# A change to a kernel

A Trainium2 kernel in raw Bass. Each change is traced through the code before it is run; then its result is given, and at the end why.

## The inputs

The reference program's inputs, by name, type and shape:

~~~text
x: float32 [256, 512]
src: int32 [4096]
dst: int32 [4096]
edge_weight: float32 [4096]
L0_gnn_weight: float32 [512, 512]
L0_gnn_bias: float32 [512]
L1_gnn_ln_gamma: float32 [512]
L1_gnn_ln_beta: float32 [512]
L1_gnn_cheb_W: float32 [5, 512, 512]
L1_gnn_cheb_b: float32 [512]
L1_gnn_lin_W: float32 [512, 512]
L1_gnn_lin_b: float32 [512]
~~~

## The kernel

This version passes the check below.

~~~python
from contextlib import ExitStack
import numpy as np
import concourse.bass as bass
import concourse.mybir as mybir
F32 = mybir.dt.float32
F32R = mybir.dt.float32r
BF16 = mybir.dt.bfloat16
I32 = mybir.dt.int32
ALU = mybir.AluOpType
ACT = mybir.ActivationFunctionType
P = 128
N = 256
NH = N // P
E = 4096
EC = E // P
D = 512
DC = D // P
K = 5
EPS = 1e-5
GRP = 8
NG = EC // GRP
LOW_BY_ACT = [0]
NW = 1 + K + 1
LIN = NW - 1
W_SLOT = [0, 1, 0, 2, 1, 3, 0]
RAW = 2
PIECE = 2
PC = DC // PIECE
def build(nc, x, edges, edge_w, w0, wt, cols, rows, out):
    ctx = ExitStack()
    with ctx:
        def sb(name, shape, dt, where=ctx):
            return where.enter_context(nc.sbuf_tensor(name, shape, dt))
        def sem(name):
            return ctx.enter_context(nc.semaphore(name))
        x_sb = sb("x_sb", [P, NH, D], F32)
        x1 = sb("x1", [P, NH, D], F32)
        u = sb("u", [P, NH, D], F32)
        row_bias = sb("row_bias", [P, 3, D], F32)
        col_gb = sb("col_gb", [P, 2, DC], F32)
        t32 = sb("t32", [P, DC, N], F32)
        t_hi = sb("t_hi", [P, DC, N], F32R)
        t_lo = sb("t_lo", [P, DC, N], F32R)
        raw = sb("raw", [P, RAW, DC, D], F32)
        w_hi = [sb(f"w_hi{i}", [P, DC, D], F32R) for i in range(2)]
        w_lo = [sb(f"w_lo{i}", [P, DC, D], F32R) for i in range(2)]
        sup_hi = sb("sup_hi", [P, NH, D], F32R)
        sup_lo = sb("sup_lo", [P, NH, D], F32R)
        adj = sb("adj", [P, NH, N], F32R)
        iota_i = sb("iota_i", [P, N], I32)
        iota = sb("iota", [P, N], BF16)
        eye = sb("eye", [P, P + N], F32)
        ones = sb("ones", [P, P], F32)
        ones_r = sb("ones_r", [P, 2], F32R)
        half_neg = sb("half_neg", [P, NH], F32)
        ed_i = sb("ed_i", [P, 2, EC], I32)
        ed_f = sb("ed_f", [P, 2, EC], F32)
        ew = sb("ew", [P, EC], F32)
        ew_hi = sb("ew_hi", [P, EC], F32R)
        ew_lo = sb("ew_lo", [P, EC], F32)
        x_sum = sb("x_sum", [P, NH], F32)
        x_nmean = sb("x_nmean", [P, NH], F32)
        x_sq = sb("x_sq", [P, NH], F32)
        scratch = sb("scratch", [P, D], F32)
        stats = sb("stats", [P, 2, NH, 6], F32)
        mv = sb("mv", [P, 2, NH, 2], F32)
        ve = sb("ve", [P, 2, NH], F32)
        rs = sb("rs", [P, 2, NH], F32)
        eps1 = sb("eps1", [P, NH], F32)
        deg0 = sb("deg0", [P, NH], F32)
        dn = sb("dn", [P, NH], F32)
        sup_scale = sb("sup_scale", [P, NH], F32)
        degw = sb("degw", [P, NH], F32)
        deg_not = sb("deg_not", [P, NH], F32)
        deg_safe = sb("deg_safe", [P, NH], F32)
        dpow = sb("dpow", [P, NH], F32)
        dinv = sb("dinv", [P, NH], F32)
        dinv_m2 = sb("dinv_m2", [P, NH], F32)
        edge_mem = ExitStack()
        onehot = sb("onehot", [P, EC, 2, N], BF16, edge_mem)
        wdst_r = sb("wdst_r", [P, EC, 2, N], F32R, edge_mem)
        src_r = sb("src_r", [P, 2, GRP, N], F32R, edge_mem)
        edge_mem.close()
        w_hi += [sb(f"w_hi{i}", [P, DC, D], F32R) for i in (2, 3)]
        w_lo += [sb(f"w_lo{i}", [P, DC, D], F32R) for i in (2, 3)]
        a_lo = sb("a_lo", [P, NH, N], F32)
        aw = sb("aw", [P, NH, N], F32)
        diag = sb("diag", [P, NH, P], F32)
        p32 = sb("p32", [P, NH, N], F32)
        p_hi = sb("p_hi", [P, NH, N], F32R)
        p_lo = sb("p_lo", [P, NH, N], F32R)
        b32 = sb("b32", [P, K, NH, D], F32)
        b_hi = [sb(f"b_hi{i}", [P, NH, D], F32R) for i in range(2)]
        b_lo = [sb(f"b_lo{i}", [P, NH, D], F32R) for i in range(2)]
        act_out = sb("act_out", [P, NH, D], F32)
        leaky = sb("leaky", [P, NH, D], F32)
        res = sb("res", [P, NH, D], F32)
        bank = [ctx.enter_context(nc.psum_tensor(f"bank{i}", [P, D], F32)) for i in range(8)]
        pair_a, pair_b, pair_c, pair_d = (bank[2 * i:2 * i + 2] for i in range(4))
        count_ps, agg_ps = pair_a, pair_a
        t_ps = pair_b
        sup_ps, aw_ps = pair_c, pair_d
        deg_ps, bc_ps = pair_a[0], pair_c[0]
        z_ps = {4: pair_a, 3: pair_b, 2: pair_d, 1: pair_c, 0: pair_a}
        lin_ps = pair_b
        in_edges, in_ew, in_cols, in_rows = (sem(n) for n in ("in_edges", "in_ew", "in_cols", "in_rows"))
        in_x = [sem(f"in_x{i}") for i in range(NH)]
        in_w = [sem(f"in_w{i}") for i in range(RAW)]
        out_done = sem("out_done")
        iota_made, iota_cast, eye_clear, eye_made, ones_made, onesr_made, half_made = (sem(n) for n in (
            "iota_made", "iota_cast", "eye_clear", "eye_made", "ones_made", "onesr_made", "half_made"))
        edges_cast, ew_hi_made, ew_ready = sem("edges_cast"), sem("ew_hi_made"), sem("ew_ready")
        onehots = sem("onehots")
        wdst_hi, wdst_lo, wdst_lo_act = sem("wdst_hi"), sem("wdst_lo"), sem("wdst_lo_act")
        srcs = sem("srcs")
        srcs_used = sem("srcs_used")
        stats_made, mv_made, u_made, ve_made, rs_made, eps1_made = (sem(n) for n in (
            "stats_made", "mv_made", "u_made", "ve_made", "rs_made", "eps1_made"))
        xb_made = sem("xb_made")
        sum_made, mean_made, sq_made = sem("sum_made"), sem("mean_made"), sem("sq_made")
        u1_made = sem("u1_made")
        whi_made, wlo_made = sem("whi_made"), sem("wlo_made")
        turned, thi_made, tlo_made = sem("turned"), sem("thi_made"), sem("tlo_made")
        counted, adj_made, deg_done, deg_copied, dn_made, sscale_made = (sem(n) for n in (
            "counted", "adj_made", "deg_done", "deg_copied", "dn_made", "sscale_made"))
        sup_done, suphi_made, suplo_made, agg_done, x1_made, x1b_made = (sem(n) for n in (
            "sup_done", "suphi_made", "suplo_made", "agg_done", "x1_made", "x1b_made"))
        xn_made, xturned, t32_made, xhi_made, xlo_made = (sem(n) for n in (
            "xn_made", "xturned", "t32_made", "xhi_made", "xlo_made"))
        aw_done, alo_made, aw_made, guard1, guard2, dpow_made, dinv_made, dinv2_made = (sem(n) for n in (
            "aw_done", "alo_made", "aw_made", "guard1", "guard2", "dpow_made", "dinv_made", "dinv2_made"))
        diag_made, bc_done, p32_made, phi_made, plo_made = (sem(n) for n in (
            "diag_made", "bc_done", "p32_made", "phi_made", "plo_made"))
        z_done = sem("z_done")
        y_done = sem("y_done")
        b32_made, bhi_made, blo_made = sem("b32_made"), sem("bhi_made"), sem("blo_made")
        b2c_made, lin_done, xl_made, g_made, leaky_made, res_made = (sem(n) for n in (
            "b2c_made", "lin_done", "xl_made", "g_made", "leaky_made", "res_made"))
        block = ctx.enter_context(nc.Block())
        @block.sync
        def _(sp):
            sp.dma_start(ed_i[:], edges).then_inc(in_edges, 16)
            for h in range(NH):
                sp.dma_start(x_sb[:, h], x[h * P:(h + 1) * P, :]).then_inc(in_x[h], 16)
            sp.dma_start(ew[:], edge_w).then_inc(in_ew, 16)
            for s in range(NW):
                src = w0 if s == 0 else wt[s - 1]
                if s >= RAW:
                    sp.wait_ge(whi_made, PIECE * (s - RAW + 1))
                    sp.wait_ge(wlo_made, PIECE * (s - RAW + 1))
                sp.dma_start(raw[:, s % RAW], src.rearrange("(c p) f -> p c f", p=P)).then_inc(in_w[s % RAW], 16)
                if s == 0:
                    sp.dma_start(row_bias[:], rows).then_inc(in_rows, 16)
                    sp.dma_start(col_gb[:], cols).then_inc(in_cols, 16)
            for h in range(NH):
                sp.wait_ge(res_made, h + 1)
                sp.dma_start(out[h * P:(h + 1) * P, :], res[:, h]).then_inc(out_done, 16)
            sp.wait_ge(out_done, 16 * NH)
        @block.gpsimd
        def _(pool):
            nc.gpsimd.iota(iota_i[:], pattern=[[1, N]], base=0, channel_multiplier=0).then_inc(iota_made, 1)
            nc.gpsimd.memset(eye[:], 0.0).then_inc(eye_clear, 1)
            nc.gpsimd.memset(half_neg[:], -0.5).then_inc(half_made, 1)
            pool.wait_ge(eye_clear, 1)
            nc.gpsimd.affine_select(out=eye[:], in_=eye[:], compare_op=ALU.not_equal, fill=1.0, base=P,
                                    pattern=[[-1, P + N]], channel_multiplier=1).then_inc(eye_made, 1)
            nc.gpsimd.memset(ones[:], 1.0).then_inc(ones_made, 1)
            pool.wait_ge(half_made, 1)
            pool.wait_ge(ve_made, 1)
            nc.gpsimd.tensor_tensor(rs[:, 0], ve[:, 0], half_neg[:], ALU.pow).then_inc(rs_made, 1)
            pool.wait_ge(deg_copied, 1)
            nc.gpsimd.tensor_tensor(dn[:], deg0[:], half_neg[:], ALU.pow).then_inc(dn_made, 1)
            pool.wait_ge(rs_made, 1)
            pool.wait_ge(dn_made, 1)
            nc.gpsimd.tensor_tensor(sup_scale[:], dn[:], rs[:, 0], ALU.mult).then_inc(sscale_made, 1)
            pool.wait_ge(ve_made, 2)
            nc.gpsimd.tensor_tensor(rs[:, 1], ve[:, 1], half_neg[:], ALU.pow).then_inc(rs_made, 1)
            pool.wait_ge(guard2, 1)
            nc.gpsimd.tensor_tensor(dpow[:], deg_safe[:], half_neg[:], ALU.pow).then_inc(dpow_made, 1)
        @block.scalar
        def _(act):
            def high(s):
                slot = W_SLOT[s]
                act.wait_ge(in_w[s % RAW], 16 * (s // RAW + 1))
                if s == 2:
                    act.wait_ge(sup_done, NH)
                elif slot >= 2:
                    act.wait_ge(aw_done, NH)
                elif s == 4:
                    act.wait_ge(y_done, NH)
                elif s == 6:
                    act.wait_ge(z_done, 1)
                for p in range(PIECE):
                    part = slice(p * PC, (p + 1) * PC)
                    nc.scalar.activation(w_hi[slot][:, part], raw[:, s % RAW, part], ACT.Copy).then_inc(whi_made, 1)
            def wdst(g, part):
                scale, made = ((ew_hi[:].bitcast(F32), wdst_hi), (ew_lo[:], wdst_lo_act))[part]
                act.wait_ge(ew_ready, 1)
                for c in range(g * GRP, (g + 1) * GRP):
                    act.wait_ge(onehots, c + 1)
                    last = nc.scalar.activation(wdst_r[:, c, part], onehot[:, c, 1], ACT.Copy,
                                                scale=scale[:, c:c + 1])
                    if part == 0:
                        last.then_inc(made, 1)
                if part == 1:
                    last.then_inc(made, 1)
            def src_group(g):
                act.wait_ge(onehots, GRP * (g + 1))
                if g >= 2:
                    act.wait_ge(srcs_used, g - 1)
                nc.scalar.activation(src_r[:, g % 2], onehot[:, g * GRP:(g + 1) * GRP, 0], ACT.Copy).then_inc(srcs, 1)
            for h in range(NH):
                act.wait_ge(in_x[h], 16)
                nc.scalar.activation(scratch[:], x_sb[:, h], ACT.Copy, accum_out=x_sum[:, h:h + 1]).then_inc(sum_made, 1)
                act.wait_ge(sum_made, h + 1)
            for h in range(NH):
                act.wait_ge(mean_made, h + 1)
                nc.scalar.activation(u[:, h], x_sb[:, h], ACT.Relu, bias=x_nmean[:, h:h + 1]).then_inc(u_made, 1)
            high(0)
            for h in range(NH):
                nc.scalar.activation(scratch[:], x_sb[:, h], ACT.Square, bias=x_nmean[:, h:h + 1],
                                     accum_out=x_sq[:, h:h + 1]).then_inc(sq_made, 1)
                act.wait_ge(sq_made, h + 1)
            for i in range(2):
                act.wait_ge(turned, NH)
                nc.scalar.activation(t_hi[:, 2 * i:2 * i + 2], t_ps[i][:].rearrange("p (c n) -> p c n", c=2),
                                     ACT.Copy).then_inc(thi_made, 1)
            wdst(0, 0)
            src_group(0)
            wdst(0, 1)
            act.wait_ge(deg_done, 1)
            nc.scalar.activation(deg0[:], deg_ps[:, 0:2 * NH].rearrange("p (h t) -> p h t", t=2)[:, :, 0],
                                 ACT.Copy).then_inc(deg_copied, 1)
            for h in range(NH):
                act.wait_ge(sscale_made, 1)
                act.wait_ge(sup_done, h + 1)
                nc.scalar.activation(sup_hi[:, h], sup_ps[h][:], ACT.Copy,
                                     scale=sup_scale[:, h:h + 1]).then_inc(suphi_made, 1)
            wdst(1, 0)
            src_group(1)
            high(1)
            wdst(2, 0)
            act.wait_ge(in_cols, 16)
            act.wait_ge(xturned, NH)
            for c in range(DC):
                nc.scalar.activation(t32[:, c], t_ps[c // 2][:, (c % 2) * N:(c % 2 + 1) * N], ACT.Identity,
                                     scale=col_gb[:, 0, c:c + 1], bias=col_gb[:, 1, c:c + 1]).then_inc(t32_made, 1)
            def b_copy(i, k):
                for h in range(NH):
                    act.wait_ge(y_done, NH * i + h + 1)
                    nc.scalar.activation(b32[:, k, h], z_ps[k][h][:], ACT.Copy).then_inc(b32_made, 1)
            src_group(2)
            src_group(3)
            high(2)
            wdst(3, 0)
            b_copy(0, 4)
            for h in range(NH):
                act.wait_ge(aw_done, h + 1)
                nc.scalar.activation(a_lo[:, h], aw_ps[h][:, N:2 * N], ACT.Copy).then_inc(alo_made, 1)
            high(3)
            act.wait_ge(p32_made, NH)
            nc.scalar.activation(p_hi[:], p32[:], ACT.Copy).then_inc(phi_made, 1)
            high(4)
            b_copy(1, 3)
            high(5)
            high(6)
        @block.vector
        def _(dve):
            nc.vector.memset(ones_r[:].bitcast(F32), 1.0).then_inc(onesr_made, 1)
            dve.wait_ge(iota_made, 1)
            nc.vector.tensor_copy(iota[:], iota_i[:]).then_inc(iota_cast, 1)
            dve.wait_ge(in_edges, 16)
            nc.vector.tensor_copy(ed_f[:], ed_i[:]).then_inc(edges_cast, 1)
            dve.wait_ge(edges_cast, 1)
            dve.wait_ge(iota_cast, 1)
            def onehot_chunks(first, count):
                for j in range(count):
                    for side in (0, 1):
                        made = nc.vector.tensor_scalar(onehot[:, first + j, side], iota[:],
                                                       ed_f[:, side, bass.ds(first + j, 1)], None, ALU.is_equal)
                    made.then_inc(onehots, 1)
            def wdst_low(g):
                chunks = slice(g * GRP, (g + 1) * GRP)
                dve.wait_ge(ew_ready, 1)
                dve.wait_ge(onehots, (g + 1) * GRP)
                nc.vector.tensor_tensor(wdst_r[:, chunks, 1], onehot[:, chunks, 1],
                                        ew_lo[:, chunks].unsqueeze(2).broadcast_to([P, GRP, N]),
                                        ALU.mult).then_inc(wdst_lo, 1)
            def low(s, p):
                part = slice(p * PC, (p + 1) * PC)
                slot = W_SLOT[s]
                dve.wait_ge(whi_made, PIECE * s + p + 1)
                nc.vector.tensor_tensor(w_lo[slot][:, part], raw[:, s % RAW, part],
                                        w_hi[slot][:, part].bitcast(F32), ALU.subtract).then_inc(wlo_made, 1)
            onehot_chunks(0, GRP)
            dve.wait_ge(in_ew, 16)
            nc.vector.tensor_copy(ew_hi[:], ew[:]).then_inc(ew_hi_made, 1)
            dve.wait_ge(ew_hi_made, 1)
            nc.vector.tensor_tensor(ew_lo[:], ew[:], ew_hi[:].bitcast(F32), ALU.subtract).then_inc(ew_ready, 1)
            for h in range(NH):
                dve.wait_ge(sum_made, h + 1)
                nc.vector.tensor_scalar(x_nmean[:, h:h + 1], x_sum[:, h:h + 1], -1.0 / D, None,
                                        ALU.mult).then_inc(mean_made, 1)
            body = (EC - GRP) // 2
            with dve.Fori(0, 2) as i:
                onehot_chunks(i * body + GRP, body)
            dve.wait_ge(sq_made, NH)
            nc.vector.tensor_scalar(ve[:, 0], x_sq[:], 1.0 / D, EPS, ALU.mult, ALU.add).then_inc(ve_made, 1)
            for i in range(2):
                dve.wait_ge(thi_made, i + 1)
                nc.vector.tensor_tensor(t_lo[:, 2 * i:2 * i + 2], t_ps[i][:].rearrange("p (c n) -> p c n", c=2),
                                        t_hi[:, 2 * i:2 * i + 2].bitcast(F32), ALU.subtract).then_inc(tlo_made, 1)
            dve.wait_ge(eye_made, 1)
            for q in range(NH):
                dve.wait_ge(counted, 1)
                nc.vector.scalar_tensor_tensor(out=adj[:, q], in0=count_ps[q][:, 0:N], scalar=1.0,
                                               in1=eye[:, P - q * P:P - q * P + N], op0=ALU.min,
                                               op1=ALU.add).then_inc(adj_made, 1)
            low(0, 0)
            low(0, 1)
            dve.wait_ge(in_rows, 16)
            for h in range(NH):
                nc.vector.tensor_tensor(x_sb[:, h], x_sb[:, h], row_bias[:, 0], ALU.add).then_inc(xb_made, 1)
            for h in range(NH):
                dve.wait_ge(suphi_made, h + 1)
                nc.vector.scalar_tensor_tensor(out=sup_lo[:, h], in0=sup_ps[h][:], scalar=sup_scale[:, h:h + 1],
                                               in1=sup_hi[:, h].bitcast(F32), op0=ALU.mult,
                                               op1=ALU.subtract).then_inc(suplo_made, 1)
            wdst_low(1)
            for h in range(NH):
                dve.wait_ge(agg_done, h + 1)
                dve.wait_ge(dn_made, 1)
                dve.wait_ge(xb_made, h + 1)
                nc.vector.scalar_tensor_tensor(out=x1[:, h], in0=agg_ps[h][:], scalar=dn[:, h:h + 1],
                                               in1=x_sb[:, h], op0=ALU.mult, op1=ALU.add).then_inc(x1_made, 1)
            for h in range(NH):
                dve.wait_ge(x1_made, h + 1)
                nc.vector.bn_stats(stats[:, 0, h], x1[:, h]).then_inc(stats_made, 1)
            for h in range(NH):
                dve.wait_ge(stats_made, h + 1)
                nc.vector.bn_aggr(mv[:, 0, h], stats[:, 0, h]).then_inc(mv_made, 1)
            for h in range(NH):
                dve.wait_ge(mv_made, h + 1)
                nc.vector.tensor_scalar(u[:, h], x1[:, h], mv[:, 0, h, 0:1], 0.0,
                                        ALU.subtract, ALU.max).then_inc(u1_made, 1)
            nc.vector.tensor_scalar(eps1[:], mv[:, 0, :, 1], EPS, EPS, ALU.add, ALU.mult).then_inc(eps1_made, 1)
            for h in range(NH):
                dve.wait_ge(u1_made, h + 1)
                nc.vector.bn_stats(stats[:, 1, h], u[:, h]).then_inc(stats_made, 1)
            for h in range(NH):
                dve.wait_ge(stats_made, NH + h + 1)
                nc.vector.bn_aggr(mv[:, 1, h], stats[:, 1, h]).then_inc(mv_made, 1)
            dve.wait_ge(mv_made, 2 * NH)
            dve.wait_ge(eps1_made, 1)
            nc.vector.tensor_tensor(ve[:, 1], mv[:, 1, :, 1], eps1[:], ALU.add).then_inc(ve_made, 1)
            low(1, 0)
            for h in range(NH):
                dve.wait_ge(rs_made, 2)
                nc.vector.tensor_scalar(u[:, h], u[:, h], mv[:, 1, h, 0:1], rs[:, 1, h:h + 1],
                                        ALU.subtract, ALU.mult).then_inc(xn_made, 1)
            for c in range(0, DC, 2):
                dve.wait_ge(t32_made, c + 2)
                if c == 0:
                    dve.wait_ge(sup_done, NH)
                nc.vector.tensor_copy(t_hi[:, c:c + 2], t32[:, c:c + 2]).then_inc(xhi_made, 1)
                dve.wait_ge(xhi_made, c // 2 + 1)
                nc.vector.tensor_tensor(t_lo[:, c:c + 2], t32[:, c:c + 2], t_hi[:, c:c + 2].bitcast(F32),
                                        ALU.subtract).then_inc(xlo_made, 1)
            def b_split(i, k):
                hi, lo = b_hi[i % 2], b_lo[i % 2]
                if k < 3:
                    for h in range(NH):
                        dve.wait_ge(y_done, NH * i + h + 1)
                        nc.vector.tensor_tensor(b32[:, k, h], z_ps[k][h][:], b32[:, k + 2, h],
                                                ALU.subtract).then_inc(b32_made, 1)
                scale = 0.5 if k == 1 else 1.0
                for h in range(NH):
                    dve.wait_ge(b32_made, NH * i + h + 1)
                    nc.vector.tensor_scalar(hi[:, h], b32[:, k, h], scale, None, ALU.mult).then_inc(bhi_made, 1)
                for h in range(NH):
                    dve.wait_ge(bhi_made, NH * i + h + 1)
                    nc.vector.scalar_tensor_tensor(out=lo[:, h], in0=b32[:, k, h], scalar=scale,
                                                   in1=hi[:, h].bitcast(F32), op0=ALU.mult,
                                                   op1=ALU.subtract).then_inc(blo_made, 1)
            low(1, 1)
            wdst_low(2)
            low(2, 0)
            low(2, 1)
            wdst_low(3)
            for h in range(NH):
                nc.vector.tensor_tensor(x1[:, h], x1[:, h], row_bias[:, 2], ALU.add).then_inc(x1b_made, 1)
            for h in range(NH):
                dve.wait_ge(alo_made, h + 1)
                nc.vector.scalar_tensor_tensor(out=aw[:, h], in0=aw_ps[h][:, 0:N], scalar=1.0, in1=a_lo[:, h],
                                               op0=ALU.mult, op1=ALU.add,
                                               accum_out=degw[:, h:h + 1]).then_inc(aw_made, 1)
            dve.wait_ge(aw_made, NH)
            nc.vector.tensor_scalar(deg_not[:], degw[:], 0.0, None, ALU.is_le).then_inc(guard1, 1)
            dve.wait_ge(guard1, 1)
            nc.vector.scalar_tensor_tensor(out=deg_safe[:], in0=degw[:], scalar=0.0, in1=deg_not[:],
                                           op0=ALU.max, op1=ALU.add).then_inc(guard2, 1)
            dve.wait_ge(dpow_made, 1)
            nc.vector.scalar_tensor_tensor(out=dinv[:], in0=degw[:], scalar=0.0, in1=dpow[:],
                                           op0=ALU.is_gt, op1=ALU.mult).then_inc(dinv_made, 1)
            dve.wait_ge(dinv_made, 1)
            nc.vector.tensor_scalar(dinv_m2[:], dinv[:], -2.0, None, ALU.mult).then_inc(dinv2_made, 1)
            for h in range(NH):
                nc.vector.tensor_scalar(diag[:, h], eye[:, P:2 * P], dinv[:, h:h + 1], None,
                                        ALU.mult).then_inc(diag_made, 1)
            b_split(0, 4)
            low(3, 0)
            low(3, 1)
            dve.wait_ge(dinv2_made, 1)
            dve.wait_ge(bc_done, 1)
            for h in range(NH):
                nc.vector.scalar_tensor_tensor(out=p32[:, h], in0=aw[:, h], scalar=dinv_m2[:, h:h + 1],
                                               in1=bc_ps[:, 0:N], op0=ALU.mult, op1=ALU.mult).then_inc(p32_made, 1)
            dve.wait_ge(phi_made, 1)
            nc.vector.tensor_tensor(p_lo[:], p32[:], p_hi[:].bitcast(F32), ALU.subtract).then_inc(plo_made, 1)
            low(4, 0)
            low(4, 1)
            b_split(1, 3)
            low(5, 0)
            low(5, 1)
            b_split(2, 2)
            low(6, 0)
            low(6, 1)
            for h in range(NH):
                nc.vector.tensor_tensor(b32[:, 0, h], b32[:, 2, h], row_bias[:, 1],
                                        ALU.subtract).then_inc(b2c_made, 1)
            b_split(3, 1)
            xl = b32[:, 4]
            for h in range(NH):
                dve.wait_ge(lin_done, h + 1)
                dve.wait_ge(x1b_made, h + 1)
                nc.vector.tensor_tensor(xl[:, h], lin_ps[h][:], x1[:, h], ALU.add).then_inc(xl_made, 1)
            for h in range(NH):
                dve.wait_ge(y_done, NH * 4 + h + 1)
                dve.wait_ge(b2c_made, h + 1)
                nc.vector.tensor_tensor(act_out[:, h], z_ps[0][h][:], b32[:, 0, h],
                                        ALU.subtract).then_inc(g_made, 1)
                dve.wait_ge(g_made, h + 1)
                nc.vector.scalar_tensor_tensor(out=leaky[:, h], in0=act_out[:, h], scalar=0.01,
                                               in1=act_out[:, h], op0=ALU.mult, op1=ALU.max).then_inc(leaky_made, 1)
                dve.wait_ge(leaky_made, h + 1)
                dve.wait_ge(xl_made, h + 1)
                nc.vector.tensor_tensor(res[:, h], leaky[:, h], xl[:, h], ALU.add).then_inc(res_made, 1)
        @block.tensor
        def _(pe):
            def count_chunk(c, first, last):
                for q in range(NH):
                    mm = nc.tensor.matmul(count_ps[q][:, 0:N], onehot[:, c, 1, q * P:(q + 1) * P],
                                          onehot[:, c, 0], start=first, stop=last)
                return mm
            def count_group(g, first=False, last=False):
                for j in range(GRP):
                    pe.wait_ge(onehots, g * GRP + j + 1)
                    mm = count_chunk(g * GRP + j, first and j == 0, last and j == GRP - 1)
                return mm
            count_group(0, first=True)
            pe.wait_ge(eye_made, 1)
            for h in range(NH):
                pe.wait_ge(u_made, h + 1)
                for c in range(DC):
                    mm = nc.tensor.transpose(t_ps[c // 2][:, (c % 2) * N + h * P:(c % 2) * N + (h + 1) * P],
                                             u[:, h, c * P:(c + 1) * P], eye[:, P:2 * P])
                mm.then_inc(turned, 1)
            with pe.Fori(1, NG - 1) as g:
                count_group(g)
            def low_wait(s):
                pe.wait_ge(wlo_made, PIECE * (s + 1))
            def times_weight(ps, s, h, terms, first, last):
                slot = W_SLOT[s]
                for n, (a, w) in enumerate(terms):
                    for c in range(DC):
                        mm = nc.tensor.matmul(ps[h][:], (t_hi, t_lo)[a][:, c, h * P:(h + 1) * P],
                                              (w_hi, w_lo)[w][slot][:, c],
                                              start=first and n == 0 and c == 0,
                                              stop=last and n == len(terms) - 1 and c == DC - 1)
                return mm
            pe.wait_ge(thi_made, 2)
            pe.wait_ge(whi_made, PIECE)
            for h in range(NH):
                times_weight(sup_ps, 0, h, [(0, 0)], True, False)
            count_group(NG - 1, last=True).then_inc(counted, 1)
            pe.wait_ge(tlo_made, 2)
            for h in range(NH):
                times_weight(sup_ps, 0, h, [(1, 0)], False, False)
            pe.wait_ge(adj_made, NH)
            pe.wait_ge(onesr_made, 1)
            for h in range(NH):
                for q in range(NH):
                    mm = nc.tensor.matmul(deg_ps[:, 2 * h:2 * h + 2], adj[:, q, h * P:(h + 1) * P], ones_r[:],
                                          start=q == 0, stop=q == NH - 1)
            mm.then_inc(deg_done, 1)
            low_wait(0)
            for h in range(NH):
                times_weight(sup_ps, 0, h, [(0, 1)], False, True).then_inc(sup_done, 1)
            def weighted(g, chunks=range(GRP)):
                pe.wait_ge(srcs, g + 1)
                if g in LOW_BY_ACT:
                    pe.wait_ge(wdst_lo_act, LOW_BY_ACT.index(g) + 1)
                else:
                    pe.wait_ge(wdst_lo, g + 1 - sum(a < g for a in LOW_BY_ACT))
                for j in chunks:
                    c = g * GRP + j
                    pe.wait_ge(wdst_hi, c + 1)
                    for m in range(NH):
                        mm = nc.tensor.matmul(aw_ps[m][:], src_r[:, g % 2, j, m * P:(m + 1) * P],
                                              wdst_r[:, c].rearrange("p t n -> p (t n)"),
                                              start=c == 0, stop=c == EC - 1)
                        if c == EC - 1:
                            mm.then_inc(aw_done, 1)
                if j == GRP - 1 and c < EC - 1:
                    mm.then_inc(srcs_used, 1)
            weighted(0, range(GRP // 2))
            pe.wait_ge(deg_copied, 1)
            for h in range(NH):
                for part, made, tile in ((0, suphi_made, sup_hi), (1, suplo_made, sup_lo)):
                    for q in range(NH):
                        pe.wait_ge(made, q + 1)
                        mm = nc.tensor.matmul(agg_ps[h][:], adj[:, q, h * P:(h + 1) * P], tile[:, q],
                                              start=part == 0 and q == 0, stop=part == 1 and q == NH - 1)
                mm.then_inc(agg_done, 1)
            weighted(0, range(GRP // 2, GRP))
            weighted(1)
            for h in range(NH):
                pe.wait_ge(xn_made, h + 1)
                pe.wait_ge(tlo_made, 2)
                for c in range(DC):
                    mm = nc.tensor.transpose(t_ps[c // 2][:, (c % 2) * N + h * P:(c % 2) * N + (h + 1) * P],
                                             u[:, h, c * P:(c + 1) * P], eye[:, P:2 * P])
                mm.then_inc(xturned, 1)
            def z_term(s, ps, closes):
                pe.wait_ge(whi_made, PIECE * (s + 1))
                for h in range(NH):
                    times_weight(ps, s, h, [(0, 0)], True, False)
                pe.wait_ge(xlo_made, 2)
                for h in range(NH):
                    times_weight(ps, s, h, [(1, 0)], False, False)
                low_wait(s)
                for h in range(NH):
                    mm = times_weight(ps, s, h, [(0, 1)], False, closes is not None)
                    if closes is not None:
                        mm.then_inc(closes, 1)
                    elif h == NH - 1:
                        mm.then_inc(z_done, 1)
            def propagate(i, k):
                hi, lo = b_hi[(i - 1) % 2], b_lo[(i - 1) % 2]
                for h in range(NH):
                    for n, (pt, bt, made) in enumerate(((p_hi, hi, bhi_made), (p_lo, hi, bhi_made),
                                                        (p_hi, lo, blo_made))):
                        for m in range(NH):
                            pe.wait_ge(made, NH * (i - 1) + m + 1)
                            mm = nc.tensor.matmul(z_ps[k][h][:], pt[:, m, h * P:(h + 1) * P], bt[:, m],
                                                  start=False, stop=n == 2 and m == NH - 1)
                    mm.then_inc(y_done, 1)
            pe.wait_ge(xhi_made, 2)
            pe.wait_ge(x1_made, NH)
            z_term(1, z_ps[4], y_done)
            weighted(2)
            weighted(3)
            z_term(2, z_ps[3], None)
            pe.wait_ge(ones_made, 1)
            pe.wait_ge(diag_made, NH)
            nc.tensor.matmul(bc_ps[:, 0:N], ones[:], diag[:].rearrange("p h n -> p (h n)"), start=True,
                             stop=True).then_inc(bc_done, 1)
            z_term(3, z_ps[2], None)
            pe.wait_ge(plo_made, 1)
            propagate(1, 3)
            z_term(4, z_ps[1], None)
            propagate(2, 2)
            z_term(5, z_ps[0], None)
            propagate(3, 1)
            z_term(6, lin_ps, lin_done)
            propagate(4, 0)
def kernel(x, src, dst, edge_weight, L0_gnn_weight, L0_gnn_bias, L1_gnn_ln_gamma, L1_gnn_ln_beta,
           L1_gnn_cheb_W, L1_gnn_cheb_b, L1_gnn_lin_W, L1_gnn_lin_b):
    import concourse.bacc as bacc
    from concourse.bass_utils import run_bass_kernel_spmd
    a = {k: np.asarray(v) for k, v in locals().items() if k not in ("bacc", "run_bass_kernel_spmd")}
    cheb = a["L1_gnn_cheb_W"]
    arrays = {
        "x": a["x"],
        "edges": np.stack([a["src"].reshape(P, EC), a["dst"].reshape(P, EC)], axis=1),
        "edge_w": a["edge_weight"].reshape(P, EC),
        "w0": a["L0_gnn_weight"],
        "wt": np.stack([cheb[k].T for k in range(K - 1, -1, -1)] + [a["L1_gnn_lin_W"].T]),
        "cols": np.stack([a[n].reshape(DC, P).T for n in ("L1_gnn_ln_gamma", "L1_gnn_ln_beta")], axis=1),
        "rows": np.broadcast_to(np.stack([a["L0_gnn_bias"], a["L1_gnn_cheb_b"], a["L1_gnn_lin_b"]]), (P, 3, D)),
    }
    arrays = {n: np.ascontiguousarray(v) for n, v in arrays.items()}
    nc = bacc.Bacc("TRN2", target_bir_lowering=False, num_devices=1)
    aps = [nc.dram_tensor(n, v.shape, mybir.dt.from_np(v.dtype), kind="ExternalInput").ap()
           for n, v in arrays.items()]
    aps.append(nc.dram_tensor("out", (N, D), F32, kind="ExternalOutput").ap())
    build(nc, *aps)
    return run_bass_kernel_spmd(nc, [arrays], core_ids=[0]).results[0]["out"]
~~~

## The check

Each version is built for the chip and then run in the instruction-level simulator with its race detector on. The run must end, and the outputs must be finite and agree with the reference within bounds. A version can fail by a data race, a semaphore race, a deadlock, NaN or inf, wrong values, a read of memory that it has not written, or a refusal by the build. The simulator fills memory that was never written with NaN and refuses most reads of bytes that still belong to an earlier tile. The race detector takes semaphore waits and drains, with what follows from them, as order. Queue order serves between TensorE's matmuls and transposes, except in the row-tile case below; on another engine it does not order a compute instruction's write after an earlier compute instruction's read, whatever the distance. It also counts as data races, when nothing orders them, two engines on one PSUM bank and 32-partition quadrant, reads included; two matmuls from different row tiles of one tiling mode into one bank and quadrant; and two Pool instructions in which different Q7 cores both read or both write the same 16 partitions, the cores being counted from each operand's start partition. A wait on an engine's compute instruction covers its earlier compute instructions. Most reads of SBUF or PSUM bytes last written under another tensor's name are refused, padding included.

## Change 1, to the kernel above

~~~diff
--- before.py
+++ after.py
@@ -19,10 +19,10 @@
 EPS = 1e-5
 GRP = 8
 NG = EC // GRP
-LOW_BY_ACT = [0]
+LOW_BY_ACT = [0, 1]
 NW = 1 + K + 1
 LIN = NW - 1
-W_SLOT = [0, 1, 0, 2, 1, 3, 0]
+W_SLOT = [0, 1, 0, 1, 2, 3, 0]
 RAW = 2
 PIECE = 2
 PC = DC // PIECE
@@ -89,9 +89,11 @@
         p32 = sb("p32", [P, NH, N], F32)
         p_hi = sb("p_hi", [P, NH, N], F32R)
         p_lo = sb("p_lo", [P, NH, N], F32R)
-        b32 = sb("b32", [P, K, NH, D], F32)
-        b_hi = [sb(f"b_hi{i}", [P, NH, D], F32R) for i in range(2)]
-        b_lo = [sb(f"b_lo{i}", [P, NH, D], F32R) for i in range(2)]
+        b_mem = sb("b_mem", [P, K - 1, NH, D], F32)
+        b32 = [b_mem[:, k] for k in range(K - 1)] + [x_sb]
+        b_hi = [sup_hi, sb("b_hi1", [P, NH, D], F32R)]
+        b_lo = [sup_lo, sb("b_lo1", [P, NH, D], F32R)]
+        xl = sb("xl", [P, NH, D], F32)
         act_out = sb("act_out", [P, NH, D], F32)
         leaky = sb("leaky", [P, NH, D], F32)
         res = sb("res", [P, NH, D], F32)
@@ -100,8 +102,8 @@
         count_ps, agg_ps = pair_a, pair_a
         t_ps = pair_b
         sup_ps, aw_ps = pair_c, pair_d
-        deg_ps, bc_ps = pair_a[0], pair_c[0]
-        z_ps = {4: pair_a, 3: pair_b, 2: pair_d, 1: pair_c, 0: pair_a}
+        deg_ps, bc_ps = pair_a[0], pair_a[0]
+        z_ps = {4: pair_a, 3: pair_b, 2: pair_c, 1: pair_d, 0: pair_a}
         lin_ps = pair_b
         in_edges, in_ew, in_cols, in_rows = (sem(n) for n in ("in_edges", "in_ew", "in_cols", "in_rows"))
         in_x = [sem(f"in_x{i}") for i in range(NH)]
@@ -125,8 +127,8 @@
             "counted", "adj_made", "deg_done", "deg_copied", "dn_made", "sscale_made"))
         sup_done, suphi_made, suplo_made, agg_done, x1_made, x1b_made = (sem(n) for n in (
             "sup_done", "suphi_made", "suplo_made", "agg_done", "x1_made", "x1b_made"))
-        xn_made, xturned, t32_made, xhi_made, xlo_made = (sem(n) for n in (
-            "xn_made", "xturned", "t32_made", "xhi_made", "xlo_made"))
+        xn_made, xturned, t32_made, t32_made_dve, xhi_made, xlo_made = (sem(n) for n in (
+            "xn_made", "xturned", "t32_made", "t32_made_dve", "xhi_made", "xlo_made"))
         aw_done, alo_made, aw_made, guard1, guard2, dpow_made, dinv_made, dinv2_made = (sem(n) for n in (
             "aw_done", "alo_made", "aw_made", "guard1", "guard2", "dpow_made", "dinv_made", "dinv2_made"))
         diag_made, bc_done, p32_made, phi_made, plo_made = (sem(n) for n in (
@@ -186,17 +188,17 @@
                     act.wait_ge(sup_done, NH)
                 elif slot >= 2:
                     act.wait_ge(aw_done, NH)
-                elif s == 4:
+                elif s == 3:
                     act.wait_ge(y_done, NH)
                 elif s == 6:
                     act.wait_ge(z_done, 1)
                 for p in range(PIECE):
                     part = slice(p * PC, (p + 1) * PC)
                     nc.scalar.activation(w_hi[slot][:, part], raw[:, s % RAW, part], ACT.Copy).then_inc(whi_made, 1)
-            def wdst(g, part):
+            def wdst(g, part, chunks=range(GRP)):
                 scale, made = ((ew_hi[:].bitcast(F32), wdst_hi), (ew_lo[:], wdst_lo_act))[part]
                 act.wait_ge(ew_ready, 1)
-                for c in range(g * GRP, (g + 1) * GRP):
+                for c in (g * GRP + j for j in chunks):
                     act.wait_ge(onehots, c + 1)
                     last = nc.scalar.activation(wdst_r[:, c, part], onehot[:, c, 1], ACT.Copy,
                                                 scale=scale[:, c:c + 1])
@@ -228,36 +230,39 @@
             wdst(0, 0)
             src_group(0)
             wdst(0, 1)
+            wdst(1, 0, range(2))
             act.wait_ge(deg_done, 1)
             nc.scalar.activation(deg0[:], deg_ps[:, 0:2 * NH].rearrange("p (h t) -> p h t", t=2)[:, :, 0],
                                  ACT.Copy).then_inc(deg_copied, 1)
+            wdst(1, 0, range(2, 6))
             for h in range(NH):
                 act.wait_ge(sscale_made, 1)
                 act.wait_ge(sup_done, h + 1)
                 nc.scalar.activation(sup_hi[:, h], sup_ps[h][:], ACT.Copy,
                                      scale=sup_scale[:, h:h + 1]).then_inc(suphi_made, 1)
-            wdst(1, 0)
+            wdst(1, 0, range(6, GRP))
             src_group(1)
+            wdst(1, 1)
             high(1)
-            wdst(2, 0)
             act.wait_ge(in_cols, 16)
             act.wait_ge(xturned, NH)
-            for c in range(DC):
+            for c in range(DC // 2):
                 nc.scalar.activation(t32[:, c], t_ps[c // 2][:, (c % 2) * N:(c % 2 + 1) * N], ACT.Identity,
                                      scale=col_gb[:, 0, c:c + 1], bias=col_gb[:, 1, c:c + 1]).then_inc(t32_made, 1)
             def b_copy(i, k):
                 for h in range(NH):
                     act.wait_ge(y_done, NH * i + h + 1)
-                    nc.scalar.activation(b32[:, k, h], z_ps[k][h][:], ACT.Copy).then_inc(b32_made, 1)
+                    nc.scalar.activation(b32[k][:, h], z_ps[k][h][:], ACT.Copy).then_inc(b32_made, 1)
+            wdst(2, 0)
             src_group(2)
+            high(2)
+            b_copy(0, 4)
+            wdst(3, 0)
             src_group(3)
-            high(2)
-            wdst(3, 0)
-            b_copy(0, 4)
+            high(3)
             for h in range(NH):
                 act.wait_ge(aw_done, h + 1)
                 nc.scalar.activation(a_lo[:, h], aw_ps[h][:, N:2 * N], ACT.Copy).then_inc(alo_made, 1)
-            high(3)
             act.wait_ge(p32_made, NH)
             nc.scalar.activation(p_hi[:], p32[:], ACT.Copy).then_inc(phi_made, 1)
             high(4)
@@ -326,7 +331,6 @@
                 nc.vector.scalar_tensor_tensor(out=sup_lo[:, h], in0=sup_ps[h][:], scalar=sup_scale[:, h:h + 1],
                                                in1=sup_hi[:, h].bitcast(F32), op0=ALU.mult,
                                                op1=ALU.subtract).then_inc(suplo_made, 1)
-            wdst_low(1)
             for h in range(NH):
                 dve.wait_ge(agg_done, h + 1)
                 dve.wait_ge(dn_made, 1)
@@ -358,10 +362,18 @@
                 dve.wait_ge(rs_made, 2)
                 nc.vector.tensor_scalar(u[:, h], u[:, h], mv[:, 1, h, 0:1], rs[:, 1, h:h + 1],
                                         ALU.subtract, ALU.mult).then_inc(xn_made, 1)
+            dve.wait_ge(in_cols, 16)
+            dve.wait_ge(xturned, NH)
+            for c in range(DC // 2, DC):
+                nc.vector.tensor_scalar(t32[:, c], t_ps[c // 2][:, (c % 2) * N:(c % 2 + 1) * N],
+                                        col_gb[:, 0, c:c + 1], col_gb[:, 1, c:c + 1],
+                                        ALU.mult, ALU.add).then_inc(t32_made_dve, 1)
             for c in range(0, DC, 2):
-                dve.wait_ge(t32_made, c + 2)
                 if c == 0:
+                    dve.wait_ge(t32_made, 2)
                     dve.wait_ge(sup_done, NH)
+                else:
+                    dve.wait_ge(t32_made_dve, 2)
                 nc.vector.tensor_copy(t_hi[:, c:c + 2], t32[:, c:c + 2]).then_inc(xhi_made, 1)
                 dve.wait_ge(xhi_made, c // 2 + 1)
                 nc.vector.tensor_tensor(t_lo[:, c:c + 2], t32[:, c:c + 2], t_hi[:, c:c + 2].bitcast(F32),
@@ -371,15 +383,15 @@
                 if k < 3:
                     for h in range(NH):
                         dve.wait_ge(y_done, NH * i + h + 1)
-                        nc.vector.tensor_tensor(b32[:, k, h], z_ps[k][h][:], b32[:, k + 2, h],
+                        nc.vector.tensor_tensor(b32[k][:, h], z_ps[k][h][:], b32[k + 2][:, h],
                                                 ALU.subtract).then_inc(b32_made, 1)
                 scale = 0.5 if k == 1 else 1.0
                 for h in range(NH):
                     dve.wait_ge(b32_made, NH * i + h + 1)
-                    nc.vector.tensor_scalar(hi[:, h], b32[:, k, h], scale, None, ALU.mult).then_inc(bhi_made, 1)
+                    nc.vector.tensor_scalar(hi[:, h], b32[k][:, h], scale, None, ALU.mult).then_inc(bhi_made, 1)
                 for h in range(NH):
                     dve.wait_ge(bhi_made, NH * i + h + 1)
-                    nc.vector.scalar_tensor_tensor(out=lo[:, h], in0=b32[:, k, h], scalar=scale,
+                    nc.vector.scalar_tensor_tensor(out=lo[:, h], in0=b32[k][:, h], scalar=scale,
                                                    in1=hi[:, h].bitcast(F32), op0=ALU.mult,
                                                    op1=ALU.subtract).then_inc(blo_made, 1)
             low(1, 1)
@@ -387,8 +399,9 @@
             low(2, 0)
             low(2, 1)
             wdst_low(3)
-            for h in range(NH):
-                nc.vector.tensor_tensor(x1[:, h], x1[:, h], row_bias[:, 2], ALU.add).then_inc(x1b_made, 1)
+            b_split(0, 4)
+            low(3, 0)
+            low(3, 1)
             for h in range(NH):
                 dve.wait_ge(alo_made, h + 1)
                 nc.vector.scalar_tensor_tensor(out=aw[:, h], in0=aw_ps[h][:, 0:N], scalar=1.0, in1=a_lo[:, h],
@@ -407,9 +420,6 @@
             for h in range(NH):
                 nc.vector.tensor_scalar(diag[:, h], eye[:, P:2 * P], dinv[:, h:h + 1], None,
                                         ALU.mult).then_inc(diag_made, 1)
-            b_split(0, 4)
-            low(3, 0)
-            low(3, 1)
             dve.wait_ge(dinv2_made, 1)
             dve.wait_ge(bc_done, 1)
             for h in range(NH):
@@ -417,27 +427,27 @@
                                                in1=bc_ps[:, 0:N], op0=ALU.mult, op1=ALU.mult).then_inc(p32_made, 1)
             dve.wait_ge(phi_made, 1)
             nc.vector.tensor_tensor(p_lo[:], p32[:], p_hi[:].bitcast(F32), ALU.subtract).then_inc(plo_made, 1)
+            b_split(1, 3)
             low(4, 0)
             low(4, 1)
-            b_split(1, 3)
+            for h in range(NH):
+                nc.vector.tensor_tensor(x1[:, h], x1[:, h], row_bias[:, 2], ALU.add).then_inc(x1b_made, 1)
             low(5, 0)
             low(5, 1)
             b_split(2, 2)
             low(6, 0)
             low(6, 1)
             for h in range(NH):
-                nc.vector.tensor_tensor(b32[:, 0, h], b32[:, 2, h], row_bias[:, 1],
+                nc.vector.tensor_tensor(b32[0][:, h], b32[2][:, h], row_bias[:, 1],
                                         ALU.subtract).then_inc(b2c_made, 1)
             b_split(3, 1)
-            xl = b32[:, 4]
             for h in range(NH):
                 dve.wait_ge(lin_done, h + 1)
                 dve.wait_ge(x1b_made, h + 1)
                 nc.vector.tensor_tensor(xl[:, h], lin_ps[h][:], x1[:, h], ALU.add).then_inc(xl_made, 1)
-            for h in range(NH):
                 dve.wait_ge(y_done, NH * 4 + h + 1)
                 dve.wait_ge(b2c_made, h + 1)
-                nc.vector.tensor_tensor(act_out[:, h], z_ps[0][h][:], b32[:, 0, h],
+                nc.vector.tensor_tensor(act_out[:, h], z_ps[0][h][:], b32[0][:, h],
                                         ALU.subtract).then_inc(g_made, 1)
                 dve.wait_ge(g_made, h + 1)
                 nc.vector.scalar_tensor_tensor(out=leaky[:, h], in0=act_out[:, h], scalar=0.01,
@@ -473,6 +483,8 @@
                 slot = W_SLOT[s]
                 for n, (a, w) in enumerate(terms):
                     for c in range(DC):
+                        if s == 1 and n == 0 and a == 0 and w == 0 and h == 0 and c % 2 == 0:
+                            pe.wait_ge(xhi_made, c // 2 + 1)
                         mm = nc.tensor.matmul(ps[h][:], (t_hi, t_lo)[a][:, c, h * P:(h + 1) * P],
                                               (w_hi, w_lo)[w][slot][:, c],
                                               start=first and n == 0 and c == 0,
@@ -531,23 +543,25 @@
                     mm = nc.tensor.transpose(t_ps[c // 2][:, (c % 2) * N + h * P:(c % 2) * N + (h + 1) * P],
                                              u[:, h, c * P:(c + 1) * P], eye[:, P:2 * P])
                 mm.then_inc(xturned, 1)
-            def z_term(s, ps, closes):
+            def z_term(s, ps, closes, halves=range(NH), between=None):
                 pe.wait_ge(whi_made, PIECE * (s + 1))
-                for h in range(NH):
+                for h in halves:
                     times_weight(ps, s, h, [(0, 0)], True, False)
                 pe.wait_ge(xlo_made, 2)
-                for h in range(NH):
+                for h in halves:
                     times_weight(ps, s, h, [(1, 0)], False, False)
+                if between:
+                    between()
                 low_wait(s)
-                for h in range(NH):
+                for h in halves:
                     mm = times_weight(ps, s, h, [(0, 1)], False, closes is not None)
                     if closes is not None:
                         mm.then_inc(closes, 1)
                     elif h == NH - 1:
                         mm.then_inc(z_done, 1)
-            def propagate(i, k):
+            def propagate(i, k, halves=range(NH)):
                 hi, lo = b_hi[(i - 1) % 2], b_lo[(i - 1) % 2]
-                for h in range(NH):
+                for h in halves:
                     for n, (pt, bt, made) in enumerate(((p_hi, hi, bhi_made), (p_lo, hi, bhi_made),
                                                         (p_hi, lo, blo_made))):
                         for m in range(NH):
@@ -555,25 +569,27 @@
                             mm = nc.tensor.matmul(z_ps[k][h][:], pt[:, m, h * P:(h + 1) * P], bt[:, m],
                                                   start=False, stop=n == 2 and m == NH - 1)
                     mm.then_inc(y_done, 1)
-            pe.wait_ge(xhi_made, 2)
+            def spread_dinv():
+                pe.wait_ge(ones_made, 1)
+                pe.wait_ge(diag_made, NH)
+                pe.wait_ge(b32_made, NH)
+                nc.tensor.matmul(bc_ps[:, 0:N], ones[:], diag[:].rearrange("p h n -> p (h n)"), start=True,
+                                 stop=True).then_inc(bc_done, 1)
             pe.wait_ge(x1_made, NH)
             z_term(1, z_ps[4], y_done)
             weighted(2)
+            z_term(2, z_ps[3], None)
             weighted(3)
-            z_term(2, z_ps[3], None)
-            pe.wait_ge(ones_made, 1)
-            pe.wait_ge(diag_made, NH)
-            nc.tensor.matmul(bc_ps[:, 0:N], ones[:], diag[:].rearrange("p h n -> p (h n)"), start=True,
-                             stop=True).then_inc(bc_done, 1)
-            z_term(3, z_ps[2], None)
+            z_term(3, z_ps[2], None, between=spread_dinv)
             pe.wait_ge(plo_made, 1)
             propagate(1, 3)
             z_term(4, z_ps[1], None)
             propagate(2, 2)
             z_term(5, z_ps[0], None)
             propagate(3, 1)
-            z_term(6, lin_ps, lin_done)
-            propagate(4, 0)
+            for h in range(NH):
+                z_term(6, lin_ps, lin_done, [h])
+                propagate(4, 0, [h])
 def kernel(x, src, dst, edge_weight, L0_gnn_weight, L0_gnn_bias, L1_gnn_ln_gamma, L1_gnn_ln_beta,
            L1_gnn_cheb_W, L1_gnn_cheb_b, L1_gnn_lin_W, L1_gnn_lin_b):
     import concourse.bacc as bacc
~~~

### Trace

**Step 1. The diff by hunk.**
- Constants: `LOW_BY_ACT = [0, 1]`; `W_SLOT = [0, 1, 0, 1, 2, 3, 0]`.
- SBUF: `b32` becomes four planes of `b_mem` plus `x_sb`; `b_hi[0]`/`b_lo[0]` become `sup_hi`/`sup_lo`; `xl` is its own tensor.
- PSUM: `bc_ps` moves to pair_a[0]; z_ps[2] to pair_c, z_ps[1] to pair_d.
- New semaphore `t32_made_dve`.
- ACT: high(3) waits on `y_done`; `wdst` takes chunk ranges; wdst(1,0) is split; wdst(1,1) added; t32 only for c = 0, 1; the order of groups 2 and 3, highs and b_copy changes.
- DVE: wdst_low(1) goes; t32 for c = 2, 3 added; b_split(0,4) and low(3) come earlier, b_split(1,3) before low(4), x1b later; the tail loops merge.
- PE: per-chunk `xhi_made` waits; `z_term` gains `halves` and `between`; `spread_dinv` sits inside z_term(3); z_term(2) precedes weighted(3); the last term and propagate(4) go half by half.

**Step 2. Weight slots.** Highs stay in order 0..6 and lows likewise, so `PIECE * s + p + 1` still counts correctly. Slot 1 is reused at s = 3: high(3) takes `elif s == 3: act.wait_ge(y_done, NH)`. `y_done` 2 comes from z_term(1)'s last low matmuls, the last readers of w_lo[1], which come after the last reads of w_hi[1]. All slots close.

**Step 3. Group counters.** wdst(1,0) runs chunks 8-9, 10-13, 14-15, so `wdst_hi` rises in chunk order. `wdst_lo_act` gives 1 for g = 0 and 2 for g = 1; PE waits `LOW_BY_ACT.index(g) + 1`, which is 1 and 2. For g = 2 PE waits `wdst_lo` 3 − 2 = 1, for g = 3 it waits 2; DVE makes exactly two, wdst_low(2) and wdst_low(3). `srcs_used` is 1 after the second half of group 0 and 2 after group 1, while src_group(2) and (3) wait for 1 and 2.

**Step 4. x_sb as b32[4].** Could ACT overwrite x_sb while DVE still reads it for x1? b_copy(0,4) waits `y_done` 1; PE raises that after `pe.wait_ge(x1_made, NH)`, and x1 is x_sb's last old reader. ACT's own Square reads precede DVE's `sq_made` wait, so that chain covers them too. b_split(0,4) and b_split(2,2) read x_sb under its own name, and nothing rewrites it because `xl` is separate.

**Step 5. sup_hi and sup_lo as b_hi[0] and b_lo[0].** Their old readers are the agg matmuls and DVE's sup_lo subtraction. DVE passed `agg_done` 2, and the subtraction reaches it through `suplo_made` and the agg matmuls. b_split(2,2) rewrites them after `y_done` 5 and 6, beyond propagate(1), which ended at 4. b_split(3,1) rewrites index 1 after `y_done` 7, beyond propagate(2), which ended at 6.

**Step 6. Early writes against the closed edge memory.** The question is whether moved work now writes bytes of onehot, wdst_r or src_r before `aw_done`. b_copy(0,4) writes x_sb; b_split(0,4) writes sup_hi/sup_lo; high(3) and low(3) write slot 1. All were allocated before the edge tensors. a_lo, aw, diag, p32, b_mem, b_hi1, xl and slots 2, 3 are written behind `aw_done`, directly or through `alo_made`. a_lo[:, 0] goes after `aw_done` 1 while the m = 1 matmul of chunk 31 may run. With stack placement, the tensors before a_lo fill 32768 bytes, exactly onehot's size, so a_lo begins at wdst_r chunk 0; chunk 31 starts 63488 bytes further. These are disjoint. The tensors after the close shrink by 8192 bytes, so space is no issue.

**Step 7. t32 split.** DVE waits `in_cols` and `xturned` 2, then reads t_ps[1] while ACT reads only t_ps[0]: different banks. The operation has one PSUM input and two fp32 `[P, 1]` scalars, which is legal on VectorE, and gamma and beta are applied as multiply then add. t_hi for c = 0, 1 waits `t32_made` 2; c = 2, 3 waits `t32_made_dve` 2. The `sup_done` wait at c = 0 also covers c = 2.
PE reads t_hi: at h = 0 it waits `xhi_made` 1 at c = 0 and 2 at c = 2; h = 1 follows. t_lo is behind `xlo_made` 2. The removed up-front wait is fully replaced.

**Step 8. Banks.** pair_b: z_term(2) starts after `xlo_made` 2, which follows both t_ps readers. pair_c: z_term(3) follows PE's `suphi_made` and `suplo_made` waits. pair_a[0]: could `spread_dinv` overwrite z_ps[4] under ACT's read? `pe.wait_ge(b32_made, NH)` closes it; the first two increments can only be b_copy(0,4)'s, since DVE increments this semaphore only after waiting for 4. DVE's later read of bc_ps precedes `plo_made`, waited before propagate(1), so z_term(5)'s start is safe.
pair_d: z_term(4) follows `diag_made` and `plo_made`, after a_lo and aw were read. lin_ps on pair_b: propagate(2) waits `bhi_made` 3 and 4, behind b_copy(1,3).
The start flag of `spread_dinv` clears bits in bank 0 only; the Trainium skill's PSUM page limits the zero region to the output's bank, so z_term(3)'s open groups in banks 4 and 5 keep theirs.

**Step 9. Deadlock, early part.** ACT finishes wdst(0,1) before waiting `deg_done`; PE raises it before weighted(0). The extra waits need onehots up to 16, made by a DVE loop that waits on nothing here. weighted(1) needs wdst(1,1), which waits on nothing from PE after `sup_done`. DVE's low(1,0) needs high(1), queued after wdst(1,1). `xturned` then needs weighted(1) and `xn_made`, both reachable.

**Step 10. Deadlock, middle part.** ACT runs wdst(2,0), src_group(2), high(2), b_copy(0,4), wdst(3,0), src_group(3), high(3), a_lo. b_copy needs z_term(1), which needs low(1,1), next on DVE after the t_lo writes. DVE then runs wdst_low(2), low(2), wdst_low(3), b_split(0,4), low(3), none behind weighted(3). The s = 3 load needs `whi_made` and `wlo_made` 4, available. PE's z_term(2) needs low(2), weighted(3) needs src_group(3). In z_term(3), `spread_dinv` waits for diag, which needs only a_lo and earlier work.

**Step 11. Deadlock, tail.** b_split(1,3) waits b_copy(1,3), which waits propagate(1); that needs plo, b_split(0) and low(3), all earlier. Only afterwards does PE need low(4). The s = 5 and s = 6 loads need counts 8 and 10, met by low(3) and low(4). At the end PE emits lin_done 1, y_done 9, lin_done 2, y_done 10; DVE waits in exactly that order, on separate banks per half. z_term(6,[h]) starts its own bank, and propagate(4) accumulates on z_term(5)'s group.

**Step 12. x1b.** It rewrites x1 in place later than before; its readers were covered by `stats_made` and `u1_made` waits, and xl still waits `x1b_made`.

**Step 13. Weighing.** No fault was found. The riskiest new access is the bc_ps matmul over z_ps[4] in pair_a[0], closed by `pe.wait_ge(b32_made, NH)`; next is the b_split(0,4) move before `aw_done`, closed by its targets lying outside the edge memory. The forecast is a pass.

Verdict before the run: it passes the check (chance of passing: 93 in 100).

### Result

The version passed the check.

## Why change 1 passed

A near version failed with a data race:

~~~text
RaceCondition: Single-core race (core 0)
WRITE(b_hi0) without proper synchronization with prior op READ(wdst_r) which is PE instruction #174, but this WRITE is only synchronized with PE instructions through #168.
Prior Instruction I-1234 :  PE Matmult out=[dt.float32@bank7_set:[[512, 128], [1, 512]]] in=[dt.float32r@wdst_r_set+8192:[[16384, 128], [1, 512]], dt.float32r@src_r_set+128:[[4096, 128], [1, 128]]] start_tensor_calc=False stop_tensor_calc=False tile_size=(128, 128) tile_position=(0, 0) 
[cut]
~~~

From that version to this one (the hunks that bear on the fault; 4 others are left out):

~~~diff
--- before.py
+++ after.py
@@ -90,7 +90,9 @@
         p_hi = sb("p_hi", [P, NH, N], F32R)
         p_lo = sb("p_lo", [P, NH, N], F32R)
-        b32 = sb("b32", [P, K, NH, D], F32)
-        b_hi = [sb(f"b_hi{i}", [P, NH, D], F32R) for i in range(2)]
-        b_lo = [sb(f"b_lo{i}", [P, NH, D], F32R) for i in range(2)]
+        b_mem = sb("b_mem", [P, K - 1, NH, D], F32)
+        b32 = [b_mem[:, k] for k in range(K - 1)] + [x_sb]
+        b_hi = [sup_hi, sb("b_hi1", [P, NH, D], F32R)]
+        b_lo = [sup_lo, sb("b_lo1", [P, NH, D], F32R)]
+        xl = sb("xl", [P, NH, D], F32)
         act_out = sb("act_out", [P, NH, D], F32)
         leaky = sb("leaky", [P, NH, D], F32)
~~~

`b_split(0, 4)` now stands before the `alo_made` waits, so it can run while `weighted(2)` and `weighted(3)` still read `wdst_r`. What keeps it right is `b_hi = [sup_hi, ...]` with `b_lo = [sup_lo, ...]`: both targets were allocated before `onehot`, outside the reused edge memory. Their old readers are finished, since DVE waited for `agg_done`.

The near version allocated `b_hi0` after `edge_mem.close()`. With stack placement, the weight slots fill the 32768 bytes of `onehot`. Then a_lo to p_lo (11264 bytes) and `b32` (20480) put `b_hi0` at bytes 31744 to 35840 of `wdst_r`. The message's `wdst_r_set+8192`, counted in 4-byte elements, is byte 32768: chunk 16, the first of `weighted(2)`, in bank7 (m = 1). The writer, likely the first `tensor_scalar` of `b_split(0, 4)`, is ordered only behind the h = 0 half of `z_term(1)`, through `y_done` 1 and `b32_made` 1, and `weighted(2)` comes after that on PE.

The rule is the check's: a write into reused bytes needs order after the earlier read. The message applies it, and the code gives the overlap. In the first kernel the aliasing was already there, but `b_split(0, 4)` followed `dve.wait_ge(aw_made, NH)`, which lies behind `aw_done`.

On a chip. No chip run of this version is shown, and a pass in the simulator leaves that open.

The trace in hindsight. Step 6 decided it: it asked whether moved work writes edge-memory bytes before `aw_done`, and placed `sup_hi`/`sup_lo` before the edge tensors. Its 32768, 63488 and 8192 bytes recount correctly. Step 4 closes the companion risk, `x_sb` as `b32[4]`, through `pe.wait_ge(x1_made, NH)`. Step 6's offsets rest on assumed stack placement, said openly; the near version's message fits that placement. Step 13 ranked the `bc_ps` matmul as riskiest and this move second, while the near run failed on this move. The pass settles in the simulator the bank, counter and deadlock doubts of steps 8 to 11.

To carry over. When a write moves ahead of the wait that ended the use of reused SBUF, work out which bytes its target occupies and list the old tensor's readers still queued; a differently named buffer may be the same memory.
